# A change to a kernel

A Trainium2 kernel in raw Bass. Each change is traced through the code before it is run; then its result is given, and at the end why.

## The inputs

From the reference program:

~~~python
kernel_name = 'mk_seq_preln_d1_jaxref_r4_102af7'
~~~

The reference program's inputs, by name, type and shape:

~~~text
L0_attn_x: float32 [8, 512, 256]
L0_attn_qkv_w: float32 [768, 256]
L0_attn_out_w: float32 [256, 256]
L0_ffn_w1_w: float32 [1024, 256]
L0_ffn_w1_s: float32 [1024]
L0_ffn_w2_w: float32 [1024, 256]
L0_ffn_w2_s: float32 [1024]
L0_ffn_h1_w: float32 [1024, 1024]
L0_ffn_h1_s: float32 [1024]
L0_ffn_h2_w: float32 [1024, 1024]
L0_ffn_h2_s: float32 [1024]
L0_ffn_w3_w: float32 [256, 1024]
L0_ffn_w3_s: float32 [256]
~~~

## The kernel

This version passes the check below. Parts that the changes do not touch are left out, as marked.

~~~python
import concourse.bass as bass
from concourse import mybir
# ... lines 3 to 8 stand in the diff
ACT = mybir.ActivationFunctionType
AX = mybir.AxisListType
P = 128
NB, SEQ, EMB = 8, 512, 256
HEADS, HD = 16, 16
HID = 1024
NT = SEQ // P
NF = EMB // P
NH = HID // P
HPT = P // HD
NGLOB = 4
SCALE = HD ** -0.5
LN_EPS = 1e-5
FAR_OFF = 3.0e38
UH = 4
# ... lines 24 to 32 stand in the diff
PAIRS = HEADS // 2
SPLIT_SCALE = (-SCALE, 1.0)
SAVES = 2
T_LAG, PV_LAG = 2, 3
HALVES = 2 * UNITS
GATED = 2 * NH
DEEP = 2 * NH
HALF = SEQ // 2
STEPS = UNITS + NT
SLOTS, SLOT = NH, HID
# ... lines 43 to 49 left out
SHIFT, KNOWN = 3, UNITS
MASKED_RING = 4
DOWN_BANKS = (2, 3, 0, 1)
# ... lines 53 to 61 stand in the diff
    if value > 0:
        engine.wait_ge(semaphore, value)
def layer_kernel(nc, x, qkvT, outT, ffn_w, ffn_s, s3row, rope, mask, small, out):
# ... lines 65 to 71 left out
    W_DN = W_H2 + NH * HID
    def chunk_of_weights(n):
        if n < DN_AT:
            layer, m = divmod(n, NH)
            at = (W_H1, W_H2)[layer]
# ... lines 77 to 83 left out
    with ctx:
        def sem(name):
            return ctx.enter_context(nc.semaphore(name))
# ... lines 87 to 90 left out
        def sb(name, shape, dt=F32, at=None):
            size = 4
            for n in shape[1:]:
                size *= n
            if at is None:
                at = used[0]
                used[0] = (at + size + 31) // 32 * 32
                assert used[0] <= base + arena_bytes, (name, used[0] - base, arena_bytes)
            return nc.alloc_sbuf_tensor_at(name, shape, dt, offset=at)
# ... lines 100 to 121 left out
        Sm = sb("Sm", [P, SM_RING, UH, COLS])
        PT = sb("PT", [P, 2, 2, UH, P])
# ... lines 124 to 136 left out
        v_even = sb("v_even", [P, NT, EMB])
        v_odd = sb("v_odd", [P, NT, EMB])
        split = sb("split", [P, 4, SEQ], F32R)
        inv_sum = sb("inv_sum", [P, EMB])
        rinv_wide = sb("rinv_wide", [P, HEADS, HD])
        Vg = sb("Vg", [HEADS * NGLOB, EMB])
# ... lines 143 to 153 stand in the diff
        bn1 = sb("bn1", [P, NT, 6])
        mv1 = sb("mv1", [P, NT, 2])
# ... lines 156 to 158 left out
        mv2 = sb("mv2", [P, NT, 2])
# ... lines 160 to 169 left out
        msk = sb("msk", [P, 2, KEYS])
        consts = sb("consts", [P, small.shape[1]])
        vg_mask = sb("vg_mask", [HEADS * NGLOB, HEADS])
        at = 0
        ident = consts[:, at:at + P]
        at += P
        headmask = consts[:, at:at + HPT]
# ... lines 177 to 185 stand in the diff
            return MISC if b else bank[FIRST_QK_BANKS[n]]
        def q_of(b):
            return q if b else q_first
        def k_of(b):
            return k if b else k_first
# ... lines 191 to 197 left out
        msk_loaded = sem("msk_loaded")
# ... lines 199 to 227 left out
        xnT_done = sem("xnT_done")
        qk_done = sem("qk_done")
        cos_done = sem("cos_done")
        rot_done = sem("rot_done")
        sin_done = sem("sin_done")
        rope_done = sem("rope_done")
# ... lines 234 to 236 left out
        g_done = sem("g_done")
        gs_kept = sem("gs_kept")
        gmin_done = sem("gmin_done")
# ... lines 240 to 242 left out
        v_kept = sem("v_kept")
# ... lines 244 to 247 left out
        vg_kept = sem("vg_kept")
        gs_placed = sem("gs_placed")
        s_done = sem("s_done")
        s_free = sem("s_free")
        exp_done = sem("exp_done")
        rinv_done = sem("rinv_done")
# ... lines 254 to 261 stand in the diff
        glob_kept = sem("glob_kept")
        pv_done = sem("pv_done")
        pv_kept = sem("pv_kept")
        o_done = sem("o_done")
        x1_added = sem("x1_added")
# ... lines 267 to 296 left out
        def _(sp):
# ... lines 298 to 425 left out
            sp.wait_ge(y_stored, 16 * NT * NB)
        @block.tensor
        def _(pe):
            def misc_free(r, name):
# ... lines 430 to 439 left out
                if before is None:
                    return
# ... lines 442 to 449 stand in the diff
                b = r + 2
                misc_free(r, f"t{half}")
                for t in (2 * half, 2 * half + 1):
                    pe.wait_ge(xn1_done, NT * b + t + 1)
                    for f in range(NF):
                        mm = nc.tensor.transpose(MISC[:, f * 2 * P + t % 2 * P:f * 2 * P + (t % 2 + 1) * P],
                                                 x_in[:, t, f * P:(f + 1) * P], ident)
                mm.then_inc(ln1_turned, 1)
            def qk_projection(r, n):
# ... lines 459 to 461 left out
                if n == 0:
                    pe.wait_ge(xnT_done, NF * (b + 1))
                col = kind * EMB + f * P
                for kk in range(NF):
                    mm = nc.tensor.matmul(qk_bank(b, n)[:, :], qkv_w[:, kk, col:col + P], xnT[:, kk, :],
                                          start=(kk == 0), stop=(kk == NF - 1))
                mm.then_inc(qk_done, 1)
            def global_scores(r):
                b = r + 2
                misc_free(r, "gs")
# ... lines 472 to 482 stand in the diff
                for t in tiles:
                    if b == 1:
# ... lines 485 to 491 stand in the diff
                        mm = nc.tensor.matmul(v_bank(b, t), xnT[:, kk, t * P:(t + 1) * P],
                                              qkv_w[:, kk, 2 * EMB:3 * EMB], start=(kk == 0), stop=(kk == NF - 1))
                    mm.then_inc(v_done, 1)
            def values_of_first(r):
# ... lines 496 to 498 left out
                for kk in range(NF):
                    mm = nc.tensor.matmul(MISC[0:HEADS * NGLOB, 0:EMB],
                                          xnG[:, kk, :, :].rearrange("p h j -> p (h j)"),
                                          qkv_w[:, kk, 2 * EMB:3 * EMB], start=(kk == 0), stop=(kk == NF - 1))
                mm.then_inc(vg_done, 1)
            def scores(a, n):
# ... lines 505 to 511 left out
                if a == 0:
                    pe.wait_ge(q_masked, n + 1)
                    if g % 2 == 0 and i == 0:
                        pe.wait_ge(rope_done, g + 2)
                if n:
                    pe.wait_ge(s_free, HALVES * a + 2 * n)
                elif a:
                    pe.wait_ge(mul_done, GATED * a - 2)
                lo = 0 if i else P
                for half in range(2):
                    for c2 in range(2):
                        pair = g * UH // 2 + c2
                        keys = slice(i * P + lo - P, (i + 1) * P)
                        if a:
                            lhsT, rhs = Qs[:, pair, half, :], Ks[:, pair, keys]
                        else:
                            lhsT, rhs = q_masks[:, n % MASKED_RING, 2 * c2 + half, :], k_first[:, g // 2, keys]
# ... lines 529 to 554 stand in the diff
                i, g = n // GROUPS, n % GROUPS
                f = g * UH // HPT
                pe.wait_ge(cur_kept, UNITS * a + n + 1)
                if i:
                    pe.wait_ge(prev_kept, LATER * a + n - GROUPS + 1)
                if g == 0:
                    wait(pe, pv_kept, NT * a + i)
                if a == 0 and n == 0:
                    pe.wait_ge(rot_done, 2 * NF)
                out = bank[7][:, f * P:(f + 1) * P]
                v = (v_even, v_odd)[g % 2]
                for side in ((1, 0) if i else (1,)):
                    for c in range(UH):
# ... lines 568 to 579 stand in the diff
                    pe.wait_ge(rinv_spread, NT * a + i + 1)
                    for f in range(NF):
                        mm = nc.tensor.transpose(
                            bank[7][:, EMB + f * P:EMB + (f + 1) * P],
                            rinv_wide[:, f * HPT:(f + 1) * HPT, :].rearrange("p h d -> p (h d)"), ident)
                mm.then_inc(pv_done, 1)
            def out_projection(r, i):
# ... lines 587 to 591 left out
                for f in range(NF):
                    mm = nc.tensor.matmul(MISC[:, 0:EMB], featT[:, f, i * P:(i + 1) * P], out_w[:, f, :],
                                          start=(f == 0), stop=(f == NF - 1))
                mm.then_inc(o_done, 1)
# ... lines 596 to 662 left out
            def down_tile(r, t, general):
# ... lines 664 to 673 left out
                for kk in range(NH):
# ... lines 675 to 677 left out
                    for part, h in enumerate((a_hi, a_lo)):
# ... lines 679 to 681 left out
                        mm = nc.tensor.matmul(bank[DOWN_BANKS[t]][:, 0:EMB], lhsT,
                                              rhs.bitcast(F32) if general else rhs,
                                              start=(kk == 0 and part == 0), stop=(kk == NH - 1 and part == 1))
                mm.then_inc(down_done, 1)
            def step(r, n, general):
                nq = n if r >= 0 else n - SHIFT
                a, with_a, with_q, with_f = r + 1, has_a(r), has_q(r), r >= 0
                t = n - T_LAG
                if with_a and n < UNITS:
                    scores(a, n)
# ... lines 692 to 702 stand in the diff
                    for u in (n - PV_LAG - 1, n - PV_LAG):
                        if 0 <= u < UNITS:
                            weighted_values(a, u)
                if with_a and n == UNITS + 2:
# ... lines 707 to 710 left out
                    down_tile(r, n - DEEP, general)
# ... lines 712 to 718 stand in the diff
                    qk_projection(r, nq - QK_STEP)
                if with_q and nq == GS_STEP:
                    global_scores(r)
                if with_a:
# ... lines 723 to 729 stand in the diff
                    if r == -1 and n >= UNITS:
# ... lines 731 to 767 left out
        def _(act):
            def keep_xnT(r, half):
                act.wait_ge(ln1_turned, NF * (r + 2) + half + 1)
                nc.scalar.copy(xnT[:, :, half * HALF:(half + 1) * HALF],
                               MISC[:, :].rearrange("p (f q) -> p f q", f=NF)).then_inc(xnT_done, 1)
            def split_hi(r, n):
                b, f, kind = r + 2, n // 2, n % 2
                act.wait_ge(rope_done, 2 * NF * b + n + 1)
                wait(act, split_saved[1 - f][kind], 16 * SAVES * (b - 1 + f))
                nc.scalar.activation(split[:, 2 * kind, :], (q, k)[kind][:, f, :], ACT.Copy,
                                     scale=SPLIT_SCALE[kind]).then_inc(qkhi_done, 1)
            def keep_v(r):
                b = r + 2
                if b:
                    act.wait_ge(pv_done, UNITS * b)
                else:
                    act.wait_ge(v_zeroed, 2)
                for t in range(NT):
                    act.wait_ge(v_done, NT * b + (t | 1 if b == 1 else t) + 1)
                    for unit, v in enumerate((v_even, v_odd)):
                        half = lambda tile: tile.rearrange("p (c u d) -> p c u d", u=2, d=HD)[:, :, unit, :]
# ... lines 789 to 814 stand in the diff
                sums, full, hi = ((b_sum, b_act, b_hi), (a_sum, a_act, a_hi))[layer]
                act.wait_ge(sum_kept, DEEP * r + NH * layer + m1)
                nc.scalar.activation(full[:, m0:m1, :], sums[:, m0:m1, :], ACT.Gelu)
                nc.scalar.activation(hi[:, m0:m1, :], sums[:, m0:m1, :], ACT.Gelu).then_inc(gelu_done, 1)
            def keep_x2hi(a, i):
                act.wait_ge(ln2_turned, NT * a + i + 1)
                nc.scalar.copy(x2_hi[:, :, i * P:(i + 1) * P],
                               MISC[:, 0:EMB].rearrange("p (f q) -> p f q", f=NF)).then_inc(x2hi_done, 1)
# ... lines 823 to 839 left out
            def gated(r):
                def up_hi(s):
# ... lines 842 to 844 left out
                    nc.scalar.copy(a_hi[:, m, cols], a_act[:, m, cols]).then_inc(uphi_done, 1)
                for s in range(GATED):
# ... lines 847 to 849 left out
                    nc.scalar.activation(silu[:, s % 4, :], bank[DOWN_BANKS[s % 4]][:, 0:HALF], ACT.Silu,
                                         scale=scales[:, 0, s % NH:s % NH + 1]).then_inc(silu_done, 1)
# ... lines 852 to 856 left out
            def beside_attention(r):
                a, with_a, with_q, with_f = r + 1, has_a(r), has_q(r), r >= 0
                for n in range(STEPS):
                    nq = n if r >= 0 else n - SHIFT
                    if with_q and nq - 1 in LN1_STEPS:
                        keep_xnT(r, nq - 1 - LN1_STEPS[0])
                    if with_q and 0 <= nq - QK_STEP - 2 < 2 * NF:
                        split_hi(r, nq - QK_STEP - 2)
# ... lines 865 to 872 stand in the diff
                            keep_prev(a, n - T_LAG)
# ... lines 874 to 880 stand in the diff
                        gelu(r, n // NH, 0)
# ... lines 882 to 912 left out
        def _(dve):
# ... lines 914 to 923 left out
            def rotary(b, n):
                dst = (q_of, k_of)[n % 2](b)[:, n // 2, :]
                dve.wait_ge(qk_done, 2 * NF * b + n + 1)
                if n >= 2:
                    dve.wait_ge(rope_done, 2 * NF * b + n - 1)
                nc.vector.tensor_tensor(dst, qk_bank(b, n)[:, :], cos_sin[:, 0, :], ALU.mult).then_inc(cos_done, 1)
                nc.vector.stream_shuffle(rot[:, n % 2, :], qk_bank(b, n)[:, :], [p ^ 1 for p in range(32)])\
                    .then_inc(rot_done, 1)
                if b == 0:
                    dve.wait_ge(rot_done, n + 1)
# ... lines 934 to 941 left out
            def global_keys(b):
                dve.wait_ge(rope_done, 2 * NF * (b + 1))
                nc.vector.tensor_tensor(
                    Kg[:, :, :, :], k_of(b)[:, :, 0:NGLOB].unsqueeze(2).broadcast_to([P, NF, HPT, NGLOB]),
                    headmask.unsqueeze(1).unsqueeze(3).broadcast_to([P, NF, HPT, NGLOB]), ALU.mult).then_inc(kg_done, 1)
# ... lines 947 to 958 stand in the diff
            def keep_vg(b):
# ... lines 960 to 962 left out
                nc.vector.tensor_tensor(
                    Vg[:, :].rearrange("p (h d) -> p h d", d=HD),
                    MISC[0:HEADS * NGLOB, 0:EMB].rearrange("p (h d) -> p h d", d=HD),
# ... lines 966 to 987 stand in the diff
                dve.wait_ge(exp_done, UNITS * a + GROUPS * (i + 1))
# ... lines 989 to 997 stand in the diff
                nc.vector.tensor_copy(inv_sum[:, :], bank[7][:, EMB:2 * EMB]).then_inc(inv_done, 1)
                dve.wait_ge(inv_done, NT * a + i + 1)
                nc.vector.tensor_tensor(featT[:, :, i * P:(i + 1) * P],
                                        bank[7][:, 0:EMB].rearrange("p (f q) -> p f q", f=NF),
                                        inv_sum[:, :].rearrange("p (f q) -> p f q", f=NF), ALU.mult)\
                    .then_inc(pv_kept, 1)
            def residual(a, i):
# ... lines 1005 to 1007 left out
                nc.vector.tensor_tensor(x1[:, i, :], x1[:, i, :], MISC[:, 0:EMB], ALU.add).then_inc(x1_added, 1)
                dve.wait_ge(x1_added, NT * a + i + 1)
                nc.vector.bn_stats(bn2[:, i, :], x1[:, i, :]).then_inc(bn2_done, 1)
                dve.wait_ge(bn2_done, NT * a + i + 1)
# ... lines 1012 to 1017 stand in the diff
                dve.wait_ge(x2hi_done, NT * a + i + 1)
                nc.vector.tensor_tensor(
                    x2_lo[:, :, i * P:(i + 1) * P], MISC[:, 0:EMB].rearrange("p (f q) -> p f q", f=NF),
                    x2_hi[:, :, i * P:(i + 1) * P].bitcast(F32), ALU.subtract).then_inc(x2lo_done, 1)
            def keep_sum(r, n):
                layer, m = n // NH, n % NH
                dve.wait_ge(deep_done, DEEP * r + n + 1)
                nc.vector.tensor_scalar((b_sum, a_sum)[layer][:, m, :], bank[n % 2][:, :],
                                        scales[:, 2 + layer, m:m + 1], None, ALU.mult).then_inc(sum_kept, 1)
            def finish_y(r, t):
                ps = bank[DOWN_BANKS[t]][:, 0:EMB]
                dve.wait_ge(down_done, NT * r + t + 1)
                nc.vector.tensor_tensor(ps, ps, s3[:, :], ALU.mult).then_inc(down_scaled, 1)
# ... lines 1031 to 1033 left out
                nc.vector.tensor_tensor(y_acc[:, t, :], y_acc[:, t, :], ps, ALU.add).then_inc(y_done, 1)
            def look_at_late(j):
                if j == 1:
                    dve.wait_ge(h2_staged[0], 16)
                else:
                    dve.wait_ge(late_seen, j - 1)
                    if j % 2 == 0:
# ... lines 1041 to 1046 stand in the diff
            def no_low_bits():
                dve.wait_ge(low_added, 1)
                nc.vector.tensor_scalar(exact_int[:, :], bank[0][0:1, 0:1], 0.0, None, ALU.is_ge).then_inc(low_ready, 1)
            def gated(r):
                for s in range(GATED):
                    half, m = s // NH, s % NH
# ... lines 1053 to 1055 left out
                    nc.vector.scalar_tensor_tensor(a_act[:, m, half * HALF:(half + 1) * HALF],
                                                   bank[DOWN_BANKS[s % 4]][:, HALF:SEQ], scales[:, 1, m:m + 1],
                                                   silu[:, s % 4, :], ALU.mult, ALU.mult).then_inc(mul_done, 1)
                    if s == 4:
                        keep_x2lo(r, NT - 1)
            def beside_attention(r):
                a, b, with_a, with_q, with_f = r + 1, r + 2, has_a(r), has_q(r), r >= 0
                for n in range(STEPS):
# ... lines 1064 to 1093 left out
                    if with_q:
# ... lines 1095 to 1100 left out
                        if 0 <= nq - QK_STEP - 2 < 2 * NF:
                            split_lo(b, nq - QK_STEP - 2)
                        if nq == KG_STEP:
# ... lines 1104 to 1109 stand in the diff
                        keep_global_scores(0)
                        take_global_min(0)
# ... lines 1112 to 1128 left out
            nc.vector.tensor_reduce(vg_mask[:, :], ident[0:HEADS * NGLOB, 0:HEADS * NGLOB]
                                    .rearrange("p (h j) -> p h j", j=NGLOB), AX.X, ALU.add).then_inc(mask_made, 1)
# ... lines 1131 to 1140 left out
        def _(pool):
# ... lines 1142 to 1149 left out
            def spread_first(b):
                pool.wait_ge(xnT_done, NF * b + 1)
                wait(pool, vg_done, b)
                nc.gpsimd.tensor_copy(xnG[:, :, :, :], xnT[:, :, 0:NGLOB].unsqueeze(2).broadcast_to([P, NF, HEADS, NGLOB]))\
                    .then_inc(xg_done, 1)
            def rotary(b, n):
                dst = (q_of, k_of)[n % 2](b)[:, n // 2, :]
                if b:
                    pool.wait_ge(rot_done, 2 * NF * b + n + 1)
# ... lines 1159 to 1162 left out
                nc.gpsimd.tensor_tensor(dst, dst, rot[:, n % 2, :], ALU.add).then_inc(rope_done, 1)
            def mask_queries(n):
                i, g = n // GROUPS, n % GROUPS
                pool.wait_ge(rope_done, 2 * (g // 2) + 1)
                if n >= MASKED_RING:
                    pool.wait_ge(s_done, 2 * (n - MASKED_RING) + 2)
                nc.gpsimd.tensor_tensor(
                    q_masks[:, n % MASKED_RING, :, :], q_first[:, g // 2, i * P:(i + 1) * P].unsqueeze(1).broadcast_to([P, UH, P]),
# ... lines 1171 to 1178 stand in the diff
                pool.wait_ge(rinv_done, NT * a + i + 1)
                wait(pool, pv_done, UNITS * a + GROUPS * i)
                nc.gpsimd.tensor_copy(rinv_wide[:, :, :], rinv[:, :].unsqueeze(2).broadcast_to([P, HEADS, HD]))\
# ... lines 1182 to 1202 stand in the diff
                pool.wait_ge(rstd2_done, NT * a + i + 1)
# ... lines 1204 to 1209 stand in the diff
                if slot in UP_SLOTS:
                    pool.wait_ge(up_staged, 16)
# ... lines 1212 to 1218 left out
            def deep_lo(r, layer, part):
                hi, lo, full = ((b_hi, b_lo, b_act), (a_hi, a_lo, a_act))[layer]
# ... lines 1221 to 1232 left out
            def beside_attention(r):
                a, b, with_a, with_q, with_f = r + 1, r + 2, has_a(r), has_q(r), r >= 0
                for n in range(STEPS):
                    nq = n if r >= 0 else n - SHIFT
# ... lines 1237 to 1244 left out
                    if r == -1 and n in (2, 4, 6, 8):
                        place_weights(UP_SLOTS[n // 2 - 1])
                    if with_f and n in (NH, 2 * NH):
# ... lines 1248 to 1255 stand in the diff
                            ln2(a, i)
                            if r >= 0 and i < 2:
# ... lines 1258 to 1264 left out
                    if with_q and 0 <= nq - QK_STEP - 1 < 2 * NF:
                        rotary(b, nq - QK_STEP - 1)
                    if with_f and n % NH == 5 and n < 2 * NH:
# ... lines 1268 to 1281 stand in the diff
                nc.gpsimd.memset(Qs[rows, :, half, :].bitcast(F32), 0.0).then_inc(q_zeroed, 1)
            pool.wait_ge(q_zeroed, 2)
            pool.wait_ge(consts_loaded, 16)
            ln1(0)
# ... lines 1286 to 1296 stand in the diff
                beside_attention(r)
def rope_tables(np):
    inv_freq = (np.float32(1.0) / np.float32(10000.0)
                ** (np.arange(0, HD, 2, dtype=np.float32) / np.float32(HD))).astype(np.float32)
# ... lines 1301 to 1308 left out
    before, own = np.where(kj >= qi, 0.0, FAR_OFF), np.where(kj <= qi, 0.0, FAR_OFF)
# ... lines 1310 to 1312 left out
    headmask = np.where(rows[:, None] // HD == np.arange(HPT)[None, :], -SCALE, 0.0).astype(np.float32)
    minus_half = np.full((P, 1), -0.5, np.float32)
    pick = np.zeros((P, UH * NGLOB), np.float32)
# ... lines 1316 to 1350 left out
~~~

## The check

Each version is built for the chip and then run in the instruction-level simulator with its race detector on. The run must end, and the outputs must be finite and agree with the reference within bounds. A version can fail by a data race, a semaphore race, a deadlock, NaN or inf, wrong values, a read of memory that it has not written, or a refusal by the build. The simulator fills memory that was never written with NaN and refuses most reads of bytes that still belong to an earlier tile.

## Change 1, to the kernel above

~~~diff
--- before.py
+++ after.py
@@ -3,6 +3,7 @@
 from contextlib import ExitStack
 F32 = mybir.dt.float32
 F32R = mybir.dt.float32r
+U32 = mybir.dt.uint32
 U16 = mybir.dt.uint16
 I32 = mybir.dt.int32
 ALU = mybir.AluOpType
@@ -24,9 +25,9 @@
 UNITS = NT * HEADS // UH
 GROUPS = HEADS // UH
 LATER = UNITS - GROUPS
-FAR = UNITS - 2 * GROUPS
 KEYS = 2 * P
-COLS = KEYS + NGLOB
+MORE = NGLOB + 1
+COLS = P + MORE
 SM_RING = 3
 STAT_RING = 4
 PARTS = 4
@@ -53,9 +54,9 @@
 FIRST_QK_BANKS = (0, 1, 7, 6)
 GELU_TILES = ((0, 4), (4, 6), (6, 7), (7, 8))
 BEFORE = ("t0", "t1", "gs", "vg")
-ROUND = ("t0", "t1", "qk0", "qk1", "qk2", "qk3", "o0", "gs", "o1", "pg0", "o2", "n0", "pg1", "n1", "n2", "o3",
+ROUND = ("t0", "t1", "qk0", "qk1", "qk2", "qk3", "o0", "pg0", "gs", "o1", "pg1", "o2", "n0", "pg2", "n1", "n2", "o3",
          "vg", "n3")
-OPENING = ("t0", "t1", "qk0", "qk1", "o0", "qk2", "qk3", "o1", "gs", "pg0", "o2", "n0", "pg1", "n1", "n2", "o3",
+OPENING = ("t0", "t1", "qk0", "qk1", "o0", "qk2", "qk3", "pg0", "o1", "gs", "pg1", "o2", "n0", "pg2", "n1", "n2", "o3",
            "vg", "n3")
 LN1_STEPS, QK_STEP, KG_STEP, GS_STEP = (1, 2), 3, 8, 10
 def wait(engine, semaphore, value):
@@ -143,11 +144,15 @@
         xnG = sb("xnG", [P, NF, HEADS, NGLOB])
         PgT = sb("PgT", [HEADS * NGLOB, P])
         Kg = sb("Kg", [P, NF, HPT, NGLOB])
-        Pg = sb("Pg", [P, 2, NF, UH, 2, NGLOB])
-        Gs = sb("Gs", [P, 2, HEADS, NGLOB])
-        Gs_next = sb("Gs_next", [P, 2, HEADS, NGLOB])
-        gmin = sb("gmin", [P, 2, HEADS])
-        gmin_next = sb("gmin_next", [P, 2, HEADS])
+        Pg = sb("Pg", [P, NT - 1, NF, UH, 2, NGLOB])
+        Gs = sb("Gs", [P, NT - 1, HEADS, MORE])
+        Gs_next = sb("Gs_next", [P, NT - 1, HEADS, MORE])
+        gmin = sb("gmin", [P, NT - 1, HEADS])
+        gmin_next = sb("gmin_next", [P, NT - 1, HEADS])
+        back_qk = sb("back_qk", [P, NF, SEQ - P])
+        back_pv = sb("back_pv", [P, 2, NF, UH, 2, HD])
+        back_mask = sb("back_mask", [P, NT - 1, HEADS])
+        turned_prev = sb("turned_prev", [P, P])
         smin = sb("smin", [P, STAT_RING, UH])
         rowsum = sb("rowsum", [P, 2, HEADS])
         rinv = sb("rinv", [P, HEADS])
@@ -177,9 +182,13 @@
         at += HPT
         minus_half = consts[:, at:at + 1]
         at += 1
+        pick = consts[:, at:at + UH * NGLOB]
         assert at + UH * NGLOB + 4 * UH == small.shape[1]
-        def unit_scores(n, lo=0, hi=KEYS):
+        def unit_scores(n, lo=0, hi=P):
             return Sm[:, n % SM_RING, :, lo:hi]
+        own_mask = msk[:, 0, P:KEYS]
+        merged_mask = (msk[:, 0, 0:P], msk[:, 1, 0:P])
+        turned_cur = msk[:, 1, P:KEYS]
         bank = [ctx.enter_context(nc.psum_tensor(f"bank{i}", [P, 512], F32)) for i in range(8)]
         MISC = bank[6]
         def qk_bank(b, n):
@@ -254,8 +263,14 @@
         rinv_spread = sem("rinv_spread")
         inv_done = sem("inv_done")
         pg_done = sem("pg_done")
-        cur_turned = sem("cur_turned")
-        prev_turned = sem("prev_turned")
+        turned = sem("turned")
+        masks_cleared = sem("masks_cleared")
+        masks_begun = sem("masks_begun")
+        masks_made = sem("masks_made")
+        back_done = sem("back_done")
+        back_weighed = sem("back_weighed")
+        merged = sem("merged")
+        prev_copied = sem("prev_copied")
         glob_turned = sem("glob_turned")
         cur_kept = sem("cur_kept")
         prev_kept = sem("prev_kept")
@@ -442,8 +457,8 @@
                 r, name = before
                 a, b, i = r + 1, r + 2, int(name[-1]) if name[-1].isdigit() else 0
                 done, count = {
-                    "t": (xnT_done, NF * b + i + 1), "q": (rot_done, 2 * NF * b + i + 1), "g": (gs_kept, b + 1),
-                    "v": (vg_kept, b + 1), "o": (x1_added, NT * a + i + 1), "p": (glob_kept, 2 * a + i + 1),
+                    "t": (xnT_done, NF * b + i + 1), "q": (rot_done, 2 * NF * b + i + 1), "g": (gs_kept, 2 * (b + 1)),
+                    "v": (vg_kept, b + 1), "o": (x1_added, NT * a + i + 1), "p": (glob_kept, (NT - 1) * a + i + 1),
                     "n": (x2lo_done, NT * a + i + 1)}[name[0]]
                 wait(pe, done, count)
             def ln1_transposes(r, half):
@@ -472,11 +487,17 @@
                 if b == 0:
                     pe.wait_ge(rot_done, 2 * NF)
                 pe.wait_ge(kg_done, b + 1)
-                for i in range(2):
+                for i in range(NT - 1):
                     for f in range(NF):
                         col = (i * NF + f) * HPT * NGLOB
-                        mm = nc.tensor.matmul(MISC[:, col:col + HPT * NGLOB], q_of(b)[:, f, (i + 2) * P:(i + 3) * P],
-                                              Kg[:, f, :, :].rearrange("p h j -> p (h j)"), start=True, stop=True)
+                        nc.tensor.matmul(MISC[:, col:col + HPT * NGLOB], q_of(b)[:, f, (i + 1) * P:(i + 2) * P],
+                                         Kg[:, f, :, :].rearrange("p h j -> p (h j)"), start=True, stop=True)
+                pe.wait_ge(back_done, b + 1)
+                for i in range(NT - 1):
+                    for f in range(NF):
+                        col = (NT - 1) * HEADS * NGLOB + (i * NF + f) * HPT
+                        mm = nc.tensor.matmul(MISC[:, col:col + HPT], back_qk[:, f, i * P:(i + 1) * P], headmask,
+                                              start=True, stop=True)
                 mm.then_inc(g_done, 1)
             def v_projection(r, tiles=range(NT)):
                 b = r + 2
@@ -485,7 +506,8 @@
                         if t == 0:
                             pe.wait_ge(low_ready, 1)
                     elif t < 2:
-                        wait(pe, (prev_kept, cur_kept)[t], (LATER, UNITS)[t] * (b - 1))
+                        wait(pe, cur_kept, UNITS * b)
+                        wait(pe, prev_kept, LATER * b)
                     else:
                         pe.wait_ge(v_kept, 2 * NT * b + 2 * (t - 1))
                     for kk in range(NF):
@@ -529,26 +551,21 @@
                         mm = nc.tensor.matmul(bank[2 + half][:, c2 * KEYS + lo:(c2 + 1) * KEYS], lhsT, rhs,
                                               start=True, stop=True)
                     mm.then_inc(s_done, 1)
-            def turn_cur(a, n):
+            def turn(a, n):
                 pe.wait_ge(exp_done, UNITS * a + n + 1)
-                if n:
-                    pe.wait_ge(cur_kept, UNITS * a + n)
+                if n < 2:
+                    pe.wait_ge(v_kept, 2 * NT * (a + 1))
                 else:
-                    pe.wait_ge(v_kept, 2 * NT * (a + 1))
+                    pe.wait_ge(cur_kept, UNITS * a + n - 1)
+                    if n - 2 >= GROUPS:
+                        pe.wait_ge(prev_copied, LATER * a + n - 2 - GROUPS + 1)
                 for c in range(UH):
-                    mm = nc.tensor.transpose(bank[5][:, c * P:(c + 1) * P], unit_scores(n, P)[:, c, :], ident)
-                mm.then_inc(cur_turned, 1)
-            def turn_prev(a, n):
-                if n < GROUPS:
-                    return
-                wait(pe, prev_kept, LATER * a + n - GROUPS)
-                for c in range(UH):
-                    mm = nc.tensor.transpose(bank[4][:, c * P:(c + 1) * P], Sm[:, n % SM_RING, c, 0:P], ident)
-                mm.then_inc(prev_turned, 1)
+                    mm = nc.tensor.transpose(bank[4 + n % 2][:, c * P:(c + 1) * P], unit_scores(n)[:, c, :], ident)
+                mm.then_inc(turned, 1)
             def turn_globals(r, i):
                 a = r + 1
                 misc_free(r, f"pg{i}")
-                pe.wait_ge(pg_done, FAR * a + GROUPS * (i + 1))
+                pe.wait_ge(pg_done, LATER * a + GROUPS * (i + 1))
                 nc.tensor.transpose(MISC[0:HEADS * NGLOB, 0:P], Pg[:, i, :, :, :, :].rearrange("p f c u j -> p (f c u j)"),
                                     ident).then_inc(glob_turned, 1)
             def weighted_values(a, n):
@@ -568,12 +585,17 @@
                         col = f * P + 32 * c
                         mm = nc.tensor.matmul(out[32 * c:32 * c + 32, :], v[:, i - 1 + side, col:col + 32],
                                               PT[:, n % 2, side, c, :], start=(g == 0 and side == 1),
-                                              stop=(g == GROUPS - 1 and side == (0 if i else 1) and i < 2),
+                                              stop=(g == GROUPS - 1 and not i),
                                               skip_group_check=True)
                 if g == GROUPS - 1:
-                    if i > 1:
+                    if i:
+                        pe.wait_ge(back_weighed, LATER * a + GROUPS * i)
+                        for f in range(NF):
+                            nc.tensor.matmul(bank[7][:, f * P:(f + 1) * P],
+                                             back_pv[:, i % 2, f, :, :, :].rearrange("p c u d -> p (c u d)"), ident,
+                                             start=False, stop=False, skip_group_check=True)
                         pe.wait_ge(vg_kept, a + 1)
-                        pe.wait_ge(glob_kept, 2 * a + i - 1)
+                        pe.wait_ge(glob_kept, (NT - 1) * a + i)
                         for f in range(NF):
                             mm = nc.tensor.matmul(bank[7][:, f * P:(f + 1) * P], Vg[:, f * P:(f + 1) * P], PgT[:, :],
                                                   start=False, stop=(f == NF - 1), skip_group_check=True)
@@ -692,11 +714,9 @@
                 if with_f and n < DEEP:
                     deep_quarter(r, n, 0, general)
                 if with_a and 0 <= t < UNITS:
-                    turn_cur(a, t)
+                    turn(a, t)
                 if with_f and n < DEEP:
                     deep_quarter(r, n, 1, general)
-                if with_a and 0 <= t < UNITS:
-                    turn_prev(a, t)
                 if with_f and n < DEEP:
                     deep_quarter(r, n, 2, general)
                 if with_a and n % 2 == 0:
@@ -712,7 +732,9 @@
                 if with_a and n in (UNITS, UNITS + 2):
                     ln2_transposes(r, n - UNITS)
                 if with_a and n == UNITS + 1:
-                    turn_globals(r, 1)
+                    turn_globals(r, 2)
+                if with_a and n == 9:
+                    turn_globals(r, 0)
                 if with_q and nq in LN1_STEPS:
                     ln1_transposes(r, nq - LN1_STEPS[0])
                 if with_q and 0 <= nq - QK_STEP < 2 * NF:
@@ -723,7 +745,7 @@
                     if (i := tile_at(n, 7)) is not None:
                         out_projection(r, i)
                     if n == 13:
-                        turn_globals(r, 0)
+                        turn_globals(r, 1)
             def beside_attention(r, general, first=0):
                 for n in range(first, STEPS):
                     step(r, n, general)
@@ -789,26 +811,26 @@
                         nc.scalar.copy(half(v[:, t, :]), half(v_bank(b, t))).then_inc(v_kept, 1)
             def exponentials(a, n):
                 i, g, r = n // GROUPS, n % GROUPS, n % STAT_RING
-                c0, c1 = (0 if i else P), (COLS if i > 1 else KEYS)
+                cols = COLS if i else P
                 act.wait_ge(s_free, HALVES * a + 2 * n + 2)
-                if i > 1:
-                    act.wait_ge(gs_placed, FAR * a + n - 2 * GROUPS + 1)
+                if i:
+                    act.wait_ge(gs_placed, LATER * a + n - GROUPS + 1)
                 if i > 1 and g == 0:
                     act.wait_ge(rinv_done, NT * a + i - 1)
                 for c in range(UH):
-                    row = unit_scores(n, c0, c1)[:, c, :]
+                    row = unit_scores(n, 0, cols)[:, c, :]
                     col = g // 2 * HPT + 2 * c + g % 2
                     ex = nc.scalar.activation(row, row, ACT.Exp, bias=smin[:, r, c:c + 1], scale=-1.0,
                                               accum_out=rowsum[:, i % 2, col:col + 1])
                 ex.then_inc(exp_done, 1)
             def keep_prev(a, n):
-                act.wait_ge(prev_turned, LATER * a + n - GROUPS + 1)
+                act.wait_ge(turned, UNITS * a + n + 1)
                 wait(act, pv_done, UNITS * a + n - 1)
-                nc.scalar.copy(PT[:, n % 2, 0, :, :].rearrange("p c q -> p (c q)"), bank[4][:, :])\
-                    .then_inc(prev_kept, 1)
+                nc.scalar.copy(PT[:, n % 2, 0, :, :].rearrange("p c q -> p (c q)"), bank[4 + n % 2][:, :])\
+                    .then_inc(prev_copied, 1)
             def keep_globals(a, i):
-                act.wait_ge(glob_turned, 2 * a + i + 1)
-                wait(act, pv_done, UNITS * a + (3 * GROUPS if i else 0))
+                act.wait_ge(glob_turned, (NT - 1) * a + i + 1)
+                wait(act, pv_done, UNITS * a + (GROUPS * (i + 1) if i else 0))
                 nc.scalar.copy(PgT[:, :], MISC[0:HEADS * NGLOB, 0:P]).then_inc(glob_kept, 1)
             def gelu(r, layer, part):
                 m0, m1 = GELU_TILES[part]
@@ -865,8 +887,8 @@
                     if with_f and n in (NH, 2 * NH):
                         gelu(r, n // NH - 1, 3)
                     if with_a:
-                        if n == 14:
-                            keep_globals(a, 0)
+                        if n in (10, 14):
+                            keep_globals(a, n // 14)
                         if n < UNITS:
                             exponentials(a, n)
                         if GROUPS <= n - T_LAG < UNITS:
@@ -874,7 +896,7 @@
                         if n == UNITS:
                             keep_x2hi(a, 0)
                         if n == UNITS + 1:
-                            keep_globals(a, 1)
+                            keep_globals(a, 2)
                         if n in (UNITS + 2, UNITS + 3):
                             keep_x2hi(a, n - UNITS - 1)
                     if with_f and n % NH == 4 and n < 2 * NH:
@@ -947,12 +969,15 @@
             def keep_global_scores(b):
                 dve.wait_ge(g_done, b + 1)
                 wait(dve, gs_current, b)
-                nc.vector.tensor_copy(Gs_next[:, :, :, :].rearrange("p i h j -> p (i h j)"),
-                                      MISC[:, 0:2 * HEADS * NGLOB]).then_inc(gs_kept, 1)
-                dve.wait_ge(gs_kept, b + 1)
-                nc.vector.tensor_reduce(gmin_next[:, :, :].rearrange("p i h -> p (i h)"),
-                                        Gs_next[:, :, :, :].rearrange("p i h j -> p (i h) j"),
-                                        AX.X, ALU.min).then_inc(gmin_done, 1)
+                split = (NT - 1) * HEADS * NGLOB
+                next_gs = Gs_next[:, :, :, :].rearrange("p i h j -> p (i h) j")
+                nc.vector.tensor_copy(next_gs[:, :, 0:NGLOB], MISC[:, 0:split].rearrange("p (m j) -> p m j", j=NGLOB))\
+                    .then_inc(gs_kept, 1)
+                nc.vector.tensor_tensor(next_gs[:, :, NGLOB], MISC[:, split:split + (NT - 1) * HEADS],
+                                        back_mask[:, :, :].rearrange("p i h -> p (i h)"), ALU.add).then_inc(gs_kept, 1)
+                dve.wait_ge(gs_kept, 2 * (b + 1))
+                nc.vector.tensor_reduce(gmin_next[:, :, :].rearrange("p i h -> p (i h)"), next_gs, AX.X, ALU.min)\
+                    .then_inc(gmin_done, 1)
             def take_global_min(b):
                 dve.wait_ge(gmin_done, b + 1)
                 nc.vector.tensor_copy(gmin[:, :, :], gmin_next[:, :, :]).then_inc(gmin_current, 1)
@@ -966,22 +991,29 @@
                     vg_mask[:, :].unsqueeze(2).broadcast_to([HEADS * NGLOB, HEADS, HD]), ALU.mult).then_inc(vg_kept, 1)
             def masked_min(a, n):
                 i, g, r = n // GROUPS, n % GROUPS, n % STAT_RING
-                lo = 0 if i else P
-                if n >= GROUPS + SM_RING:
-                    dve.wait_ge(prev_turned, LATER * a + n - SM_RING - GROUPS + 1)
-                elif n >= SM_RING:
-                    dve.wait_ge(cur_turned, UNITS * a + n - SM_RING + 1)
-                if n == 2 * GROUPS:
+                if n >= SM_RING:
+                    dve.wait_ge(turned, UNITS * a + n - SM_RING + 1)
+                if n == GROUPS:
                     dve.wait_ge(gmin_current, a + 1)
+                if i:
+                    for half in range(2):
+                        dve.wait_ge(s_done, HALVES * a + 2 * n + half + 1)
+                        sides = bank[2 + half][:, :].rearrange("p (c s k) -> p c s k", c=2, s=2)
+                        nc.vector.copy_predicated(sides[:, :, 1, :],
+                                                  own_mask.bitcast(U32).unsqueeze(1).broadcast_to([P, 2, P]),
+                                                  sides[:, :, 0, :]).then_inc(merged, 1)
                 for half in range(2):
-                    dve.wait_ge(s_done, HALVES * a + 2 * n + half + 1)
+                    if i:
+                        dve.wait_ge(merged, 2 * (LATER * a + n - GROUPS) + half + 1)
+                    else:
+                        dve.wait_ge(s_done, HALVES * a + 2 * n + half + 1)
                     for c2 in range(2):
                         c = 2 * c2 + half
                         h = g * UH + c
                         tt = nc.vector.tensor_tensor_reduce(
-                            out=unit_scores(n, lo)[:, c, :], in0=bank[2 + half][:, c2 * KEYS + lo:(c2 + 1) * KEYS],
-                            in1=msk[:, int(i == 1), lo:KEYS], scale=1.0,
-                            scalar=gmin[:, i - 2, h:h + 1] if i > 1 else FAR_OFF,
+                            out=unit_scores(n)[:, c, :], in0=bank[2 + half][:, c2 * KEYS + P:(c2 + 1) * KEYS],
+                            in1=merged_mask[i == 1] if i else own_mask, scale=1.0,
+                            scalar=gmin[:, i - 1, h:h + 1] if i else FAR_OFF,
                             op0=ALU.add, op1=ALU.min, accum_out=smin[:, r, c:c + 1])
                     tt.then_inc(s_free, 1)
             def inverse_sums(a, i):
@@ -989,9 +1021,10 @@
                 wait(dve, rinv_spread, NT * a + i)
                 nc.vector.reciprocal(rinv[:, :], rowsum[:, i % 2, :]).then_inc(rinv_done, 1)
             def keep_cur(a, n):
-                dve.wait_ge(cur_turned, UNITS * a + n + 1)
+                dve.wait_ge(turned, UNITS * a + n + 1)
                 wait(dve, pv_done, UNITS * a + n - 1)
-                nc.vector.tensor_copy(PT[:, n % 2, 1, :, :].rearrange("p c q -> p (c q)"), bank[5][:, :])\
+                nc.vector.tensor_tensor(PT[:, n % 2, 1, :, :], bank[4 + n % 2][:, :].rearrange("p (c q) -> p c q", q=P),
+                                        turned_cur.unsqueeze(1).broadcast_to([P, UH, P]), ALU.mult)\
                     .then_inc(cur_kept, 1)
             def keep_heads(a, i):
                 dve.wait_ge(pv_done, UNITS * a + GROUPS * (i + 1))
@@ -1012,6 +1045,8 @@
                 nc.vector.bn_aggr(mv2[:, i, :], bn2[:, i, :]).then_inc(mv2_done, 1)
             def ln2_apply(a, i):
                 dve.wait_ge(rstd2_done, NT * a + i + 1)
+                if a + 1 < NB:
+                    dve.wait_ge(back_done, a + 2)
                 nc.vector.tensor_scalar(xn2[:, i, :], x1[:, i, :], mv2[:, i, 0:1], rstd2[:, i:i + 1],
                                         ALU.subtract, ALU.mult).then_inc(xn2_done, 1)
             def keep_x2lo(a, i):
@@ -1041,6 +1076,18 @@
                         dve.wait_ge(h2_staged[j // 2], 16)
                 first = stage_a[:, 0, :].bitcast(I32)
                 nc.vector.tensor_tensor(first, first, stage_a[:, j, :].bitcast(I32), ALU.bitwise_or).then_inc(late_seen, 1)
+            def make_masks():
+                dve.wait_ge(masks_cleared, 3)
+                nc.vector.tensor_copy(msk[:, 1, 0:NGLOB], own_mask[:, 0:NGLOB]).then_inc(masks_made, 1)
+                nc.vector.scalar_tensor_tensor(turned_cur, own_mask, 1.0, ident, ALU.is_ge, ALU.add)\
+                    .then_inc(masks_begun, 1)
+                nc.vector.tensor_reduce(mv2[:, 0, 0:1], pick, AX.X, ALU.add).then_inc(masks_begun, 1)
+                dve.wait_ge(masks_begun, 2)
+                nc.vector.tensor_scalar(turned_prev[:, :], turned_cur, -1.0, 1.0, ALU.mult, ALU.add)\
+                    .then_inc(masks_made, 1)
+                nc.vector.tensor_scalar(back_mask[:, 0, :], back_mask[:, 0, :], mv2[:, 0, 0:1], FAR_OFF / UH,
+                                        ALU.add, ALU.mult).then_inc(masks_made, 1)
+                dve.wait_ge(masks_made, 3)
             def low_bits():
                 dve.wait_ge(low_summed, CHECKS + 1)
                 nc.vector.tensor_reduce(low_all[:, :], low_sum[:, :], AX.X, ALU.max).then_inc(low_found, 1)
@@ -1104,6 +1151,8 @@
                             global_keys(b)
                         if n == UNITS:
                             take_global_min(b)
+                    if r == -1 and n == 0:
+                        make_masks()
                     if r == -1 and n == 1:
                         global_keys(0)
                     if r == -1 and n == 2:
@@ -1171,8 +1220,8 @@
                     headmask[:, g % 2 * UH:(g % 2 + 1) * UH].unsqueeze(2).broadcast_to([P, UH, P]), ALU.mult)\
                     .then_inc(q_masked, 1)
             def take_global_scores(b):
-                pool.wait_ge(gs_kept, b + 1)
-                wait(pool, gs_placed, FAR * b)
+                pool.wait_ge(gs_kept, 2 * (b + 1))
+                wait(pool, gs_placed, LATER * b)
                 nc.gpsimd.tensor_copy(Gs[:, :, :, :].rearrange("p i h j -> p (i h j)"),
                                       Gs_next[:, :, :, :].rearrange("p i h j -> p (i h j)")).then_inc(gs_current, 1)
             def spread_rinv(a, i):
@@ -1182,21 +1231,41 @@
                     .then_inc(rinv_spread, 1)
             def place_global(a, n):
                 i, g, m = n // GROUPS, n % GROUPS, n - SM_RING
-                if n == 2 * GROUPS:
+                if n == GROUPS:
                     pool.wait_ge(gs_current, a + 1)
-                if m >= 2 * GROUPS:
-                    pool.wait_ge(pg_done, FAR * a + m - 2 * GROUPS + 1)
-                elif a:
-                    pool.wait_ge(pg_done, FAR * a)
-                nc.gpsimd.tensor_copy(unit_scores(n, KEYS, COLS), Gs[:, i - 2, g * UH:(g + 1) * UH, :])\
+                taken = LATER * a + max(m - GROUPS + 1, 0)
+                wait(pool, pg_done, taken)
+                wait(pool, back_weighed, taken)
+                nc.gpsimd.tensor_copy(unit_scores(n, P, COLS), Gs[:, i - 1, g * UH:(g + 1) * UH, :])\
                     .then_inc(gs_placed, 1)
             def pack_global(a, n):
                 i, g = n // GROUPS, n % GROUPS
                 pool.wait_ge(exp_done, UNITS * a + n + 1)
                 if g == 0:
-                    wait(pool, glob_turned, 2 * (a - 1) + i - 1)
-                nc.gpsimd.tensor_copy(Pg[:, i - 2, g // 2, :, g % 2, :], Sm[:, n % SM_RING, :, KEYS:COLS])\
-                    .then_inc(pg_done, 1)
+                    wait(pool, glob_turned, (NT - 1) * (a - 1) + i)
+                nc.gpsimd.tensor_copy(Pg[:, i - 1, g // 2, :, g % 2, :], unit_scores(n, P, P + NGLOB)).then_inc(pg_done, 1)
+            def weigh_back(a, n):
+                i, g = n // GROUPS, n % GROUPS
+                if n == GROUPS:
+                    pool.wait_ge(v_kept, 2 * NT * (a + 1))
+                if g == 0:
+                    wait(pool, pv_done, UNITS * a + (2 * GROUPS if i == 3 else 0))
+                values = (v_even, v_odd)[g % 2][:, i - 1, :].rearrange("p (f c u d) -> p f c u d", f=NF, u=2, d=HD)
+                nc.gpsimd.tensor_tensor(back_pv[:, i % 2, g // 2, :, g % 2, :], values[:, g // 2, :, g % 2, :],
+                                        unit_scores(n, P + NGLOB, COLS).broadcast_to([P, UH, HD]), ALU.mult)\
+                    .then_inc(back_weighed, 1)
+            def mask_prev(a, n):
+                pool.wait_ge(prev_copied, LATER * a + n - GROUPS + 1)
+                if a == 0 and n == GROUPS:
+                    pool.wait_ge(masks_made, 3)
+                side = PT[:, n % 2, 0, :, :]
+                nc.gpsimd.tensor_tensor(side, side, turned_prev[:, :].unsqueeze(1).broadcast_to([P, UH, P]), ALU.mult)\
+                    .then_inc(prev_kept, 1)
+            def products_back(b):
+                pool.wait_ge(rope_done, 2 * NF * (b + 1))
+                wait(pool, g_done, b)
+                nc.gpsimd.tensor_tensor(back_qk[:, :, :], q_of(b)[:, :, P:SEQ], k_of(b)[:, :, 0:SEQ - P], ALU.mult)\
+                    .then_inc(back_done, 1)
             def ln2(a, i):
                 rsqrt(a, i, mv2, ve2, rstd2, mv2_done, ve2_done, rstd2_done)
             def ln2_apply(a, i):
@@ -1204,6 +1273,7 @@
                 if i == 0 and a + 1 < NB:
                     pool.wait_ge(split_done, 2 * NF * (a + 1))
                     pool.wait_ge(kg_done, a + 2)
+                    pool.wait_ge(back_done, a + 2)
                 nc.gpsimd.tensor_scalar(xn2[:, i, :], x1[:, i, :], mv2[:, i, 0:1], rstd2[:, i:i + 1],
                                         ALU.subtract, ALU.mult).then_inc(xn2_done, 1)
             def place_weights(slot):
@@ -1248,8 +1318,10 @@
                         deep_lo(r, n // NH - 1, 2)
                         deep_lo(r, n // NH - 1, 3)
                     if with_a:
-                        if 2 * GROUPS <= n + 1 < UNITS:
+                        if GROUPS <= n + 1 < UNITS:
                             place_global(a, n + 1)
+                        if GROUPS <= n - T_LAG < UNITS:
+                            mask_prev(a, n - T_LAG)
                         if (i := tile_at(n, 5)) is not None:
                             spread_rinv(a, i)
                         if n < UNITS + 1 and (i := tile_at(n, 8)) is not None:
@@ -1268,14 +1340,19 @@
                         deep_lo(r, n // NH, 0)
                     if with_f and n % NH == 6 and n < 2 * NH:
                         deep_lo(r, n // NH, 1)
-                    if with_a and 2 * GROUPS <= n - 1 < UNITS:
+                    if with_q and nq == KG_STEP:
+                        products_back(b)
+                    if with_a and GROUPS <= n - 1 < UNITS:
                         pack_global(a, n - 1)
+                        weigh_back(a, n - 1)
                     if with_q and n == UNITS:
                         take_global_scores(b)
             for unit, v in enumerate((v_odd, v_even)):
                 nc.gpsimd.memset(v[:, :, :].rearrange("p t (c u d) -> p (t c) u d", u=2, d=HD)[:, :, unit, :], 0.0)\
                     .then_inc(v_zeroed, 1)
             pool.wait_ge(v_zeroed, 2)
+            nc.gpsimd.memset(back_mask[:, :, :], 0.0).then_inc(masks_cleared, 1)
+            pool.wait_ge(masks_cleared, 1)
             for half in range(2):
                 rows = slice((1 - half) * PARTS * HD, (2 - half) * PARTS * HD)
                 wait(pool, q_zeroed, half)
@@ -1286,11 +1363,15 @@
             spread_first(0)
             pool.wait_ge(rope_loaded, 16)
             rotary(0, 0)
+            pool.wait_ge(msk_loaded, 16)
+            for m in merged_mask:
+                nc.gpsimd.memset(m, 0.0).then_inc(masks_cleared, 1)
             rotary(0, 1)
             mask_queries(0)
             rotary(0, 2)
             mask_queries(1)
             rotary(0, 3)
+            products_back(0)
             beside_attention(-1)
             for r in range(NB):
                 gated(r)
~~~

### Trace

**Step 1. Hunks in order.**
- Constants: U32 is added, FAR dropped, COLS goes from 260 to P+5 = 133.
- ROUND and OPENING, the MISC user orders, now have pg0, pg1, pg2.
- Buffers: Pg, Gs and gmin grow to three tiles; back_qk, back_pv, back_mask and turned_prev are new.
- Views: `pick`, own_mask, merged_mask and turned_cur, inside consts and msk.
- Semaphores: turned, masks_*, back_done, back_weighed, merged, prev_copied.
- PE: misc_free counts, global_scores, v_projection waits, one `turn` over banks 4/5, weighted_values, step order.
- ACT: exponentials, keep_prev, keep_globals.
- DVE: keep_global_scores, masked_min with copy_predicated, keep_cur, ln2_apply, make_masks.
- Pool: place_global, pack_global, weigh_back, mask_prev, products_back, memsets.

**Step 2. Masks.** own_mask is 0 where kj <= qi, else 3.0e38. copy_predicated takes the previous tile's score where the own key lies ahead, so a merged row holds own keys k <= q and previous keys k > q. The key exactly P back becomes the extra column. turned_cur is `own_mask >= 1` plus ident, indexed [k, q], hence 1 for q >= k; turned_prev is its complement. The algebra agrees. `masks_cleared` reaches 3 only after all three memsets, and DVE waits for 3 before writing `msk[:, 1, ...]`. Pool's two msk memsets follow `msk_loaded`. The fill of `pick` is left out, so the value placed in back_mask cannot be confirmed.

**Step 3. copy_predicated operands.** Data and output are in banks 2 and 3, the mask in SBUF. The Trainium skill's PSUM page allows one PSUM tensor input to VectorE; here the data is the only one, and the output is 4-byte. For unit n >= 4 both column halves were written, because `lo = 0 if i else P`. The next PE write to these banks waits for s_free, raised after the last tensor_tensor_reduce on each half. The merged target at a=0, n=4, half=1 is 2, and two increments come. This access is ordered.

**Step 4. Sm extra columns.** Unit 7 reuses unit 4's slot: m = 4, taken = 1, so Pool waits for pg_done 1 and back_weighed 1, both raised at Pool step 5, before step 6 places unit 7. At a=1, n=4 the count is 12, all of a=0's units from n=4 on. ACT's exponentials(4) waits for gs_placed 1, from Pool step 3. That step first waits for gs_current 1; the call of take_global_scores(0) is in omitted lines, so its place cannot be judged.

**Step 5. turn, PT and back_pv.** turn(2) rewrites bank 4 after cur_kept 1, and turn(6) also after prev_copied 1, so both readers of a bank precede its next write. keep_prev copies to PT, mask_prev masks it, prev_kept then releases PE. back_pv slot 1 serves tiles 1 and 3; weigh_back(12) waits for pv_done 8, which unit 7 raises. Unit 7 itself waits for back_weighed 4, from Pool step 8. No cycle in that part.

**Step 6. PgT.** keep_globals(1) waits for pv_done 8 and keep_globals(2) for 12, the last readers of the earlier PgT. ACT calls `keep_globals(a, n // 14)`: 0 at n=10, 1 at n=14, and 2 at n=17. Unit 7 runs at PE step 10 and needs glob_kept 1, hence turn_globals(r, 0) at PE step 9. Is step 9 consistent with the order lists, by which misc_free waits for the preceding MISC user?

**Step 7. ROUND, r >= 0.** Here nq = n. LN1 is at steps 1 and 2, qk0 to qk3 at steps 3 to 6. By tile_at(n, 7), whose body is left out, o0 falls at step 7 if tiles are four steps apart, as the old lists imply. pg0 is at 9, gs at 10, o1 at 11, pg1 at 13. The list `"qk3", "o0", "pg0", "gs", "o1", "pg1"` has that order. pg2 at 17 lies after n0 at 16. This list fits.

**Step 8. OPENING, r = -1.** Now a = 0, b = 1, and `nq = n if r >= 0 else n - SHIFT` with SHIFT = 3. qk_projection(r, nq - QK_STEP) runs for n - 6 in 0..3: qk0 at step 6, qk1 at 7, qk2 at 8, qk3 at 9. gs has nq = 10, so step 13, before pg1's call further down that same step. The old order of qk1, o0, qk2 fits step 7, where out_projection follows the projection, so OPENING is this round's list.

At step 9 the printed order within `step` is:
`if with_a and n == 9: turn_globals(r, 0)`, then LN1, then `qk_projection(r, nq - QK_STEP)`.
So PE issues qk2 (step 8), pg0 (step 9), qk3 (step 9). OPENING instead says `"qk2", "qk3", "pg0"`.

**Step 9. What pg0 waits for.** turn_globals begins with `misc_free(r, f"pg{i}")`. Its body unpacks `r, name = before`; for pg0 in OPENING the predecessor is qk3. Entry "q" gives `(rot_done, 2 * NF * b + i + 1)` = 4 + 3 + 1 = 8. rot_done is incremented by DVE's stream_shuffle in rotary. rotary(1, 3) first waits for qk_done 2 * 2 * 1 + 3 + 1 = 8. The eighth qk_done comes from qk_projection(-1, 3), which sits behind the blocked wait in PE's own stream. Before it, PE has issued four projections for b=0 and three for b=1, so qk_done stops at 7 and rot_done at 7.

PE waits for rot_done 8, DVE waits for qk_done 8, and PE cannot reach the instruction that raises it. The lookup that forms `before` is left out, but the unpacked name and the counts only make sense as the preceding list entry.

**Step 10. Can another path supply it?** b = 1 uses MISC (`return MISC if b`), so qk3 is a real MISC user in this round. with_a is true at r = -1: scores and mask_queries for a = 0 run there. No printed line raises rot_done other than rotary. In the old code pg0 was at step 13, after qk3, so no such inversion existed.

**Step 11. Remaining places.** products_back(0) is issued before beside_attention(-1), so back_done 1 is available to the first global_scores. products_back(1) comes at n = 11, and ln2_apply's back_done wait comes later. The g_done operands fit bank 6: 192 + 48 columns of 512. None of these is reached first as a failure.

**Step 12. Weighing.** The MISC order inversion at step 9 of the opening round holds on every schedule, since a wait in PE's stream precedes the only instruction that can satisfy it. The unseen mask contents and the unseen gs_current call are only possible faults. The forecast is a hang in the opening round, with PE stopped before turn_globals(-1, 0).

Verdict before the run: it deadlocks (chance of passing: 5 in 100).

### Result

The version failed with a data race.

~~~text
PsumBankConflict: PSUM bank conflict (core 0): Activation READ(bank4) and the earlier DVE READ(bank4) both use PSUM bank 4, partitions 0-31, and nothing orders them: the earlier instruction is DVE instruction #117 and engine Activation is only synchronized with DVE instructions through #116.
Prior Instruction I-19137 : DVE TensorTensor wait:S[pv_done]>=3 out=[dt.float32@PT_69_set+512:[[2048, 128], [1, 512]]] in=[dt.float32@bank4_set:[[512, 128], [1, 512]], dt.float32@msk_117_set+384:[[512, 128], [0, 4], [1, 128]]] op=AluOpType.mult  update:S[cur_kept]++1
Current Instruction I-16833 : ACT TensorCopy wait:S[pv_done]>=3 out=[dt.float32@PT_69_set:[[2048, 128], [1, 512]]] in=[dt.float32@bank4_set:[[512, 128], [1, 512]]]  update:S[prev_copied]++1
~~~

## Trying a fix

The message pairs two bank 4 reads: DVE's `keep_cur` and ACT's `keep_prev`, each waiting for pv_done 3, hence a=0, n=4. Change 1 put both key sides of a unit into `bank[4 + n % 2]`; formerly ACT read bank 4 and DVE bank 5. Both readers wait for `turned` 5 and pv_done 3, which order them behind PE, not each other. ACT knows DVE through #116; `keep_cur` is #117. The repair can order the readers. ACT waiting is the safer side: `exponentials` already follows `masked_min` in ACT's step, whereas the opposite wait rests on unprinted DVE order. The message names no MISC fault, but step 9's inversion is still ahead: `turn_globals(-1, 0)` waits for rot_done 8 before PE issues the eighth projection. It belongs after `qk_projection`, as OPENING says.

~~~diff
--- before.py
+++ after.py
@@ -734,6 +734,4 @@
                 if with_a and n == UNITS + 1:
                     turn_globals(r, 2)
-                if with_a and n == 9:
-                    turn_globals(r, 0)
                 if with_q and nq in LN1_STEPS:
                     ln1_transposes(r, nq - LN1_STEPS[0])
@@ -745,6 +743,6 @@
                     if (i := tile_at(n, 7)) is not None:
                         out_projection(r, i)
-                    if n == 13:
-                        turn_globals(r, 1)
+                    if n in (9, 13):
+                        turn_globals(r, n // 13)
             def beside_attention(r, general, first=0):
                 for n in range(first, STEPS):
@@ -826,4 +824,5 @@
             def keep_prev(a, n):
                 act.wait_ge(turned, UNITS * a + n + 1)
+                act.wait_ge(cur_kept, UNITS * a + n + 1)
                 wait(act, pv_done, UNITS * a + n - 1)
                 nc.scalar.copy(PT[:, n % 2, 0, :, :].rearrange("p c q -> p (c q)"), bank[4 + n % 2][:, :])\
~~~

The count UNITS * a + n + 1 is exactly `keep_cur` of the same unit, so the reads cannot overlap. PE now issues qk3 before pg0; the old qk1, o0 pair likely shows that DVE's rotary can finish before the next scores. In ROUND pg0 stays between o0 and gs. The new risks are a cycle through unprinted DVE lines in steps 16 and 17, and a further fault hidden so far, so passing is likelier than not but unsure. Chance of passing: 66 in 100.

The patched version deadlocked.

~~~text
DeadlockException: Deadlock detected!
simulate(): machine quiescent with 18 timeline(s) still parked — deadlock:
  core 0 I-17159: parked on SemWait { wait: SyncWait { sync_type: semaphore, id: 207, ant_name: Some("glob_turned"), wait_mode: sem_ge_imm, wait_value: Some(4), wait_reg: None }, receive_overhead_ns: 4 }
  core 0 I-19716: parked on SemWait { wait: SyncWait { sync_type: semaphore, id: 192, ant_name: Some("s_done"), wait_mode: sem_ge_imm, wait_value: Some(53), wait_reg: None }, receive_overhead_ns: 7 }
  core 0 I-19718: parked on DeviceAcquire { device: Engine { engine: DVE, component: WAIT_STAGE }, role: OTHER, parts: DeviceParts { mask: 65535, mode: 0 } }
  core 0 I-19720: parked on DeviceAcquire { device: Engine { engine: DVE, component: WAIT_STAGE }, role: OTHER, parts: DeviceParts { mask: 65535, mode: 0 } }
[cut]
~~~

### A second try, on top of the first

The race is gone and the opening round completes; another fault that the first try did not treat now shows. `glob_turned` 4 is `keep_globals(1, 0)`, and s_done 53 = 32 + 20 + 1 is `masked_min(1, 10)`. So PE stands before scores(10), at pg0 of step 9, which needs pg_done 12 + 4 = 16 from Pool's `pack_global(1, 7)` late in step 8. In that step Pool first runs `ln2(a, i)` and then, under `if r >= 0 and i < 2:`, likely `ln2_apply(1, 0)`. Change 1 made it wait for back_done a + 2 = 3, which Pool's own `products_back(2)` raises further down the same step. The wait guards k, so it stays; the producer has to precede it. The message is cut.

~~~diff
--- before.py
+++ after.py
@@ -1317,4 +1317,6 @@
                         deep_lo(r, n // NH - 1, 2)
                         deep_lo(r, n // NH - 1, 3)
+                    if with_q and nq == KG_STEP:
+                        products_back(b)
                     if with_a:
                         if GROUPS <= n + 1 < UNITS:
@@ -1340,6 +1342,4 @@
                     if with_f and n % NH == 6 and n < 2 * NH:
                         deep_lo(r, n // NH, 1)
-                    if with_q and nq == KG_STEP:
-                        products_back(b)
                     if with_a and GROUPS <= n - 1 < UNITS:
                         pack_global(a, n - 1)
~~~

The products need rope_done of all four rotaries, the last issued by Pool one step earlier, and g_done of the preceding scores, so they can run at the head of the step. `back_done` 3 then precedes the wait, and `pack_global` can release PE. The opening round keeps its step 11. Later rounds and the last one have not run yet, so a further inversion or a wrong value may still show. Chance of passing: 70 in 100.

The patched version passed the check.

The patched version passed the check; it was not run on a chip. It cures both shown faults: the readers of a bank are ordered, and moving `products_back` alone separates the deadlock from the pass. The pg0 move was never tested alone. ACT's kept `turned` wait is implied by `cur_kept`. The call of `ln2_apply` and what its wait guards were guesses at left-out lines.

## Why change 1 failed

The rule is on the Trainium skill's PSUM page: two engines on one bank and quadrant must be ordered, reads against reads included. Before the change `turn_cur` filled `bank[5]` and `turn_prev` filled `bank[4]`, so each reader had its own bank. A chip would be harmed when the reads overlap: the page measures ScalarE-read with VectorE-read raising `PSUM_COLLISION`, with wrong data for colliding readers.

The second fault has its own rule, from program order: an engine that waits in its own stream for a count which only a later instruction of that stream raises can never go on, and every engine that needs its later work stops behind it. Before the change Pool's `ln2_apply` waited only for `split_done` and `kg_done` in the printed lines under `if i == 0 and a + 1 < NB:`, and Pool had no `products_back` to issue. The wait on `back_done` and its late producer came in together.

The trace in hindsight. Step 5 missed the fault. Its conclusion, "so both readers of a bank precede its next write", is true, but it orders the readers only against PE's next transpose; the step did not ask whether the two reads need an order between themselves.

Step 12 misranked the faults. Unit 4 is turned at n = 6 in the opening round, while the inversion of steps 8 to 10 blocks PE at n = 9, so the conflict is met earlier.

That inversion still follows from the printed code if the left-out lookup of `before` gives the preceding list entry, as step 9 takes it, but no run shows the hang: the first run stopped before it, and the first try moved pg0 behind `qk_projection` together with its cure of the conflict. The patched version has PE issue qk3 before pg0, in the order that OPENING lists.

Step 11 looked only at the opening round. From r = 0 on, `products_back(b)` came at n = 8, late in Pool's step, and Pool's `ln2_apply(a, 0)` waits for `back_done` at `a + 2`. The first try left that alone and deadlocked in round 0; with `products_back` moved to the head of the step, the patched version passed. The call of `ln2_apply` and the body of `tile_at` are left out, so the place of the self-wait is inferred, but the two runs differ by that move only and bear it out.

To carry over. When a change makes one PSUM bank serve two engines that each had their own, look for an order, direct or through other waits, between those two accesses themselves wherever they touch the same quadrant, even if both are reads; waits that protect the bank's next write do not order the readers. When it adds a wait to an engine that also raises the count, compare the two places within that engine's step in every kind of round, not in the opening one alone.
